# A change to a kernel

A Trainium2 kernel in raw Bass for eight cores. Each change is traced through the code before it is run; then its result is given, and at the end why.

## The inputs

From the reference program:

~~~python
kernel_name = 'mk_prb_d1_jaxref_1024_49d7ec'
~~~

The reference program's inputs, by name, type and shape, before any split over the cores:

~~~text
L0_attn_x: float32 [8, 2048, 1024]
L0_attn_norm_w: float32 [1024]
L0_attn_v_w: float32 [1024, 1024]
L0_attn_v_b: float32 [1024]
L0_attn_mx_w: float32 [3200, 1024]
L0_attn_mx_b: float32 [3200]
L0_attn_h_w: float32 [1024, 1024]
L0_attn_h_b: float32 [1024]
L0_attn_gamma: float32 [2, 128]
L0_attn_beta: float32 [2, 128]
L0_attn_alpha_rb: float32 [1, 128]
L0_attn_beta_rb: float32 [1, 128]
L0_attn_xproj_w: float32 [96, 1024]
L0_attn_dt_w: float32 [1024, 64]
L0_attn_dt_b: float32 [1024]
L0_attn_A_log: float32 [1024, 16]
L0_attn_D_p: float32 [1024]
L0_ffn_gate_w: float32 [1024, 64]
L0_ffn_shared_gate_w: float32 [1024, 1]
L0_ffn_shared_gate_up_w: float32 [1024, 4096]
L0_ffn_shared_down_w: float32 [2048, 1024]
L0_ffn_expert_gate_up_w: float32 [64, 1024, 1024]
L0_ffn_expert_down_w: float32 [64, 512, 1024]
~~~

## The kernel

This version passes the check below. Parts that the changes do not touch are left out, as marked.

~~~python
import numpy as np
import ml_dtypes
import concourse.bass as bass
import concourse.mybir as mybir
from concourse.bass import IndirectOffsetOnAxis
from concourse.bass_utils import run_bass_kernel_spmd
from contextlib import ExitStack
F32 = mybir.dt.float32
BF16 = mybir.dt.bfloat16
U32 = mybir.dt.uint32
AF = mybir.ActivationFunctionType
OP = mybir.AluOpType
AX = mybir.AxisListType
NCORES = 8
B, L, D = 8, 2048, 1024
# ... lines 16 to 18 left out
E = 64
CAP = 512
# ... lines 21 to 25 left out
NO = L // 128
DROP = 65536.0
def _host_arrays(inputs):
# ... lines 29 to 54 left out
    a["sel"] = np.tile(np.eye(32, dtype=f32), (3, 1)).astype(ml_dtypes.bfloat16)
# ... lines 56 to 67 left out
    a["identity"] = np.eye(128, dtype=f32)
    a["identity_bf"] = np.eye(128, dtype=ml_dtypes.bfloat16)
    a["ones_f"] = np.ones((128, 128), f32)
# ... lines 71 to 77 stand in the diff
    ang = np.arange(L, dtype=np.float64)[:, None] * freqs[None, :]
    a["cos2"] = asc(np.concatenate([np.cos(ang).T, np.cos(ang).T], 0).astype(f32))
    a["sin2"] = asc(np.concatenate([-np.sin(ang).T, np.sin(ang).T], 0).astype(f32))
    return a
class Region:
    def __init__(self, tensor, start, words):
        self.t, self.off, self.end = tensor, start, start + words
    def raw(self, words):
        a = self.t[:, self.off:self.off + words]
        self.off += (words + 15) & ~15
        assert self.off <= self.end, (self.off, self.end)
        return a
    def f32(self, *shape):
        a = self.raw(int(np.prod(shape)))
        return a.rearrange("p (a c) -> p a c", a=shape[0]) if len(shape) == 2 else a
    def u32(self, *shape):
        return self.raw(int(np.prod(shape))).bitcast(U32)
    def bf(self, *shape):
        n = int(np.prod(shape))
        a = self.raw((n + 1) // 2).bitcast(BF16)[:, :n]
        return a.rearrange("p (a c) -> p a c", a=shape[0]) if len(shape) == 2 else a
def build_program():
# ... lines 100 to 103 left out
    def S(name):
        if name not in sem_table:
            sem_table[name] = spare.pop(0) if spare else stk.enter_context(nc.semaphore(name))
        return sem_table[name]
    din = {}
    def dram_in(name, shape, dt=F32):
        din[name] = nc.dram_tensor(name, list(shape), dt, kind="ExternalInput").ap()
        return din[name]
    x_own = dram_in("x_own", (L, D))
    for i in range(NCORES):
        dram_in(f"xr{i}", (1024, 2048))
    for nm, shp in [
# ... lines 116 to 121 left out
        ("gate_w", (128, 8 * E)), ("sg_w", (128, 8)), ("sgu_w", (16 * 128, 8 * 256)), ("sdown_w", (ISH, D)),
# ... lines 123 to 135 stand in the diff
    xn_own_d = dram_t("xn_own_d", (L, D), BF16)
    xn2T_d = dram_t("xn2T_d", (D, L))
    base_d = dram_t("base_d", (L, D))
    rT_d = dram_t("rT_d", (D, L))
    mxT_d = dram_t("mxT_d", (D, L), BF16)
    v_d = dram_t("v_d", (L, D), BF16)
    gtab_d = dram_t("gtab_d", (E * CAP, 1), U32)
    out_all = dram_t("out_all", (E * CAP, D), BF16)
    L_d = dram_t("L_d", (D, L))
    psum = stk.enter_context(nc.psum_tensor("psum", [128, 4096], F32))
    pb = [psum[:, i * 512:(i + 1) * 512] for i in range(8)]
    AR = 50688
    ar = stk.enter_context(nc.sbuf_tensor("ar", [128, AR], F32))
    def small(name, shape, dt=F32):
        return stk.enter_context(nc.sbuf_tensor(name, list(shape), dt))
    consts = []
# ... lines 152 to 155 left out
    c_ident = const("identity", (128, 128))
# ... lines 157 to 176 left out
    norm_w = const("norm_w", (128, 8))
# ... lines 178 to 180 left out
    s_rstd = s_rs[:, 0:NO]
    s_s2 = s_rs[:, NO:2 * NO]
    s_rp1 = s_rs[:, 2 * NO:3 * NO]
    s_nmr = small("s_nmr", (128, NO))
    s_qg = small("s_qg", (128, 1))
    s_qb = small("s_qb", (128, 1))
    s_gx = small("s_gx", (128, NO * 8), U32)
# ... lines 188 to 191 left out
    A = Region(ar, 0, AR - 1024)
    s_onesf = A.f32(128)
    s_onesb = c_onesb[:, :]
    s_tri = A.bf(128)
    s_before = A.bf(7, 128)
    s_gate = A.f32(8, E)
    s_gwc = A.bf(8, E)
    s_sgw = A.bf(8)
# ... lines 200 to 203 left out
    s_xnT = A.bf(8, L)
    at_x2T = A.off
    s_x2T = A.bf(8, L)
    at_xc = A.off
    s_xc = [A.f32(8, 512) for _ in range(2)]
    at_x2c = A.off
    s_x2c = A.f32(8, 512)
    at_vw = A.off
    s_vw = A.bf(8, D)
# ... lines 213 to 225 stand in the diff
    s_dg = [A.f32(128) for _ in range(6)]
    s_m8 = A.f32(8, 8)
    s_m8o = A.f32(NO, 8)
    s_ixo = A.u32(NO * 8)
# ... lines 230 to 232 left out
    s_masko = A.bf(NO, E)
    s_bse = A.f32(E)
    s_e512 = A.f32(E)
    s_pf = s_rep
    s_V = Region(ar, at_xnb, NO * E).f32(NO, E)
    s_sc = [A.f32(E) for _ in range(2)]
    s_slot = A.f32(NO * 8)
    s_nb = A.f32(NO)
    s_e8 = Region(ar, at_dg + 512, NO * 8).f32(NO, 8)
    s_ws = A.f32(NO)
    s_sg = A.f32(NO)
# ... lines 244 to 249 stand in the diff
    s_sdw = o.bf(16, D)
    o = Region(ar, at_x2c, 4096)
    s_wgu = [o.bf(8, 256) for _ in range(4)]
# ... lines 253 to 275 stand in the diff
    turn = {}
    for what, i in SEQ:
        if what in ("XP", "V", "UP", "DN"):
# ... lines 279 to 284 left out
    UPN = {i: u for u, i in enumerate(UPS)}
    with nc.Block() as block:
# ... lines 287 to 289 left out
        def store_ln(s, i):
# ... lines 291 to 313 stand in the diff
            s.dma_start(out=s_before, in_=din["before"].rearrange("p (b c) -> p b c", b=7)).then_inc(S("const_in"), 16)
# ... lines 315 to 332 stand in the diff
                    if i >= 2:
                        s.wait_ge(S("pair_free"), turn["DN", i - 2] + 1)
                    s.dma_start(out=s_xb[i % 2], in_=x_own[i * 128:(i + 1) * 128, :]).then_inc(S(f"xb_in{i % 2}"), 16)
                    if i >= 1:
                        store_dn(s, i - 1)
            store_dn(s, NO - 1)
# ... lines 339 to 344 stand in the diff
        def _(g):
            g.dma_start(out=s_xt[0], in_=din["xr0"][0:128, :].rearrange("p (c t) -> p c t", c=8)).then_inc(S("xt_in0"), 16)
            g.dma_start(out=w_xp, in_=din["xproj_wT"].rearrange("(hc p) f -> p hc f", p=128)).then_inc(S("w_in"), 16)
# ... lines 348 to 357 stand in the diff
                if what == "R":
                    while loaded < min(64, 4 * i + 8):
                        if loaded >= 4:
                            g.wait_ge(S("r_pe"), loaded - 3)
                        b, q = divmod(loaded, 8)
# ... lines 363 to 374 stand in the diff
                elif what == "UP":
                    hf, f, sd = i
                    if hf == 0 and f == 0 and sd == 0:
                        g.wait_ge(S("v_pe"), NO)
                        g.wait_ge(S("xp_pe"), NXP)
                        g.dma_start(out=s_sdw, in_=din["sdown_w"].rearrange("(c p) d -> p c d", p=128)).then_inc(S("sdw_in"), 16)
                    u = 16 * hf + f + 3
                    if sd == 1 and 4 <= u < 32:
# ... lines 383 to 397 stand in the diff
            for h in range(8):
                mm = t.matmul(pb[6][:, 0:E], s_onesf, s_gate[:, h, :], start=(h == 0), stop=(h == 7))
            mm.then_inc(S("gm_pe"), 1)
# ... lines 401 to 425 stand in the diff
                        count_pe(t, i - 1)
                elif what == "XP":
                    n = turn[what, i]
# ... lines 429 to 436 stand in the diff
                    for h in range(8):
# ... lines 438 to 447 stand in the diff
                    t.wait_ge(S("xp_act"), i + 1)
                    for q in range(4):
                        n = turn[what, (i, q)]
                        free_pair(t, n)
                        for m in range(2):
                            mm = t.matmul(PAIR[n % 2][m][:, :], w_dt[0:64, 2 * q + m, :], s_dtin[0:64, i * 512:(i + 1) * 512],
                                          start=True, stop=True)
                        mm.then_inc(S("dt_pe"), 1)
# ... lines 456 to 467 left out
                elif what == "UP":
# ... lines 469 to 475 left out
                    for m in range(2):
                        for h in range(8):
                            mm = t.matmul(PAIR[n % 2][m][:, :], s_wgu[u % 4][:, h, m * 128:(m + 1) * 128], s_xnT[:, h, cols],
                                          start=(h == 0), stop=(h == 7))
                    mm.then_inc(S("up_pe"), 1)
                elif what == "DN":
# ... lines 482 to 486 left out
                    for d in range(2):
                        for f in range(16):
                            mm = t.matmul(PAIR[n % 2][d][:, :], s_act[:, f, (i % 8) * 128:(i % 8 + 1) * 128],
                                          s_sdw[:, f, d * 512:(d + 1) * 512], start=(f == 0), stop=(f == 15))
# ... lines 491 to 509 stand in the diff
                if what == "ST":
                    a.wait_ge(S("rr_dve"), i + 1)
                    c4 = slice(4 * i, 4 * i + 4)
                    a.activation(s_rs[:, 0:2 * NO].rearrange("p (a c) -> p a c", a=2)[:, :, c4], s_rr[:, :, c4], AF.Sqrt).then_inc(S("sq_act"), 1)
# ... lines 514 to 536 stand in the diff
                    a.wait_ge(S("xp_pe"), i + 1)
# ... lines 538 to 544 stand in the diff
                    for q in range(4):
# ... lines 546 to 549 left out
                        for m in range(2):
                            g8 = 2 * q + m
                            op = a.activation(s_xc[i % 2][:, g8, :], PAIR[n % 2][m][:, :], AF.Sigmoid, scale=-1.0,
                                              bias=s_ndtb[:, g8:g8 + 1])
# ... lines 554 to 571 left out
                elif what == "UP":
# ... lines 573 to 578 stand in the diff
                elif what == "DN":
                    a.wait_ge(S(f"xb_in{i % 2}"), 16 * (i // 2 + 1))
                    a.activation(s_xb[i % 2], s_xb[i % 2], AF.Identity, bias=s_nmr[:, i:i + 1],
                                 scale=s_rp1[:, i:i + 1]).then_inc(S("xb_act"), 1)
                elif what == "FW":
                    a.wait_ge(S("nb_dve"), 1)
                    for k in range(NO):
                        op = a.activation(s_e8[:, k, :], s_m8o[:, k, :], AF.Exp, bias=s_nb[:, k:k + 1],
                                          scale=s_rstd[:, k:k + 1], accum_out=s_ws[:, k:k + 1])
# ... lines 588 to 592 left out
        def _(v):
            chain = S("dve_chain")
            n = 0
            v.wait_ge(S("const_in"), 16 * NC)
            v.tensor_scalar(s_ndtb[:, :], dt_b[:, :], -1.0, None, OP.mult).then_inc(S("ndtb"), 1)
            v.tensor_scalar(s_qg[:, :], g0[:, :], sc128, None, OP.mult)
            v.tensor_scalar(s_qb[:, :], b0[:, :], sc128, None, OP.mult)
            v.tensor_scalar(s_e512, c_iota64[:, :], 512.0, None, OP.mult)
            v.wait_ge(S("gm_pe"), 1)
            v.scalar_tensor_tensor(s_gwc, pb[6][:, 0:E].unsqueeze(1).broadcast_to([128, 8, E]), -1.0 / D, s_gate,
                                   OP.mult, OP.add).then_inc(S("gwc"), 1)
# ... lines 604 to 612 stand in the diff
                        n += 1
                    v.wait_ge(chain, n)
                    c4 = slice(4 * i, 4 * i + 4)
                    mean = s_mv[:, c4, 0]
                    var = s_mv[:, c4, 1]
                    v.tensor_scalar(s_tmp[:, c4], var, EPS, None, OP.add).then_inc(chain, 1)
# ... lines 619 to 626 left out
                    v.tensor_scalar(s_tmp[:, c4], s_tmp[:, c4], EPS, None, OP.add).then_inc(chain, 1)
# ... lines 628 to 631 left out
                    v.tensor_scalar(s_rp1[:, c4], s_rstd[:, c4], 1.0, None, OP.add).then_inc(chain, 1)
# ... lines 633 to 656 stand in the diff
                    for j in range(8):
                        v.max(m8[:, j, :], pl[:, j * E:(j + 1) * E]).then_inc(chain, 1)
                    n += 8
                    v.wait_ge(chain, n)
                    for j in range(8):
                        v.match_replace(s_rep[:, j * E:(j + 1) * E], m8[:, j, :], pl[:, j * E:(j + 1) * E], -3e38).then_inc(chain, 1)
# ... lines 663 to 703 left out
                elif what == "DN":
# ... lines 705 to 707 left out
                    if i == 0:
                        v.wait_ge(S("sg_act"), 1)
                    if i >= 2:
                        v.wait_ge(S(f"bo_out{i % 2}"), 16 * (i // 2))
                    for d in range(2):
                        cols = slice(d * 512, (d + 1) * 512)
                        op = v.scalar_tensor_tensor(s_bo[i % 2][:, cols], PAIR[nn % 2][d][:, :], s_sg[:, i:i + 1],
# ... lines 715 to 744 stand in the diff
                        q = 8 * i + j
                        if j >= 2:
                            v.wait_ge(chain, n - 1)
                        v.scalar_tensor_tensor(s_sc[j % 2], c_iota64[:, :], s_ixf[:, q:q + 1], s_V[:, i, :],
                                               OP.is_equal, OP.mult, accum_out=s_slot[:, q:q + 1]).then_inc(chain, 1)
                        n += 1
                    v.wait_ge(chain, n)
                    v.tensor_copy(s_gx[:, 8 * i:8 * i + 8], s_slot[:, 8 * i:8 * i + 8]).then_inc(S("gx"), 1)
# ... lines 753 to 764 left out
    A = Region(ar, 0, AR - 1024)
# ... lines 766 to 769 left out
    s_xB = A.f32(1024)
# ... lines 771 to 778 stand in the diff
    s_eact = [A.bf(4, 512) for _ in range(2)]
# ... lines 780 to 785 stand in the diff
    PB, PC = psum[:, 0:1024], psum[:, 1024:2048]
    PG, PU, PT, PO = pb[4], pb[5], pb[6], pb[7]
    def scan_step(r):
        ph, q = divmod(r, 64)
        nn, g = divmod(q, 4)
        gh, c2 = divmod(ph, 2)
        return ph, c2, nn, g, (4 * gh + g) * NST + nn
    with nc.Block() as block:
        def load_uL(s, ph):
            gh, c2 = divmod(ph, 2)
            cols = slice(c2 * 1024, (c2 + 1) * 1024)
# ... lines 797 to 904 left out
        def _(s):
            for sem in of_first:
                s.sem_clear(sem)
            for half in range(2):
                if half:
                    s.wait_ge(S("gt_pe"), half)
                s.dma_start(out=s_gtraw, in_=gtab_d[half * 16384:(half + 1) * 16384, :].rearrange(
                    "(g i) x -> g (i x)", g=128)).then_inc(S("gt_in"), 16)
# ... lines 913 to 918 stand in the diff
# ... lines 919 to 924 left out
            gather(g, last, 0)
            for ex in range(E):
                if ex + 1 < E:
                    gather(g, last, ex + 1)
# ... lines 929 to 934 stand in the diff
# ... lines 935 to 937 left out
                t.transpose(PT[:, 0:128], s_gtraw.bitcast(F32), c_ident[:, :]).then_inc(S("gt_pe"), 1)
# ... lines 939 to 1000 left out
        def _(v):
# ... lines 1002 to 1004 left out
            for r in range(NU):
# ... lines 1006 to 1032 left out
                v.tensor_tensor(s_hy, s_hh, PC, OP.mult).then_inc(S("scan_hy"), 1)
# ... lines 1034 to 1036 left out
                    v.wait_ge(S("scan_cry"), 64 * (ph // 2 + 1))
# ... lines 1038 to 1064 stand in the diff
    s_xh = [A.f32(512) for _ in range(2)]
# ... lines 1066 to 1069 left out
    s_snm = A.f32(NO)
# ... lines 1071 to 1089 stand in the diff
    PU, PH, PC, PT = pb[4], pb[5], pb[6], pb[7]
    NP1 = 36
    TBN = [0]
    for ib in range(NO):
        TBN.append(TBN[-1] + (2 if ib >= 8 else 1))
    ORDER = []
    for G in range(5):
# ... lines 1097 to 1105 left out
    with nc.Block() as block:
        def load_g(s, G):
            s.dma_start(out=s_mxT[0], in_=mxT_d.rearrange("(g p) t -> p g t", p=128)[
                :, :, G * 512:(G + 1) * 512]).then_inc(S("mxg_in"), 16)
        def store(s, q):
            i, d = divmod(q, 2)
            s.wait_ge(S("fin"), q + 1)
            s.dma_start(out=y_out[i * 128:(i + 1) * 128, d * 512:(d + 1) * 512], in_=s_o[q % 2]).then_inc(S(f"y_out{q % 2}"), 16)
# ... lines 1114 to 1121 stand in the diff
            s.dma_start(out=s_bs[1][0:1, :], in_=din["hb_row"][:, 512:1024]).then_inc(S("brow_in"), 16)
            for cc in range(4):
                if cc:
                    s.wait_ge(S("rot"), 4 * cc)
                s.dma_start(out=s_csn, in_=din["cos2"][:, cc * 512:(cc + 1) * 512]).then_inc(S("cs_in"), 16)
                s.dma_start(out=s_sn2, in_=din["sin2"][:, cc * 512:(cc + 1) * 512]).then_inc(S("cs_in"), 16)
# ... lines 1128 to 1134 left out
            for what, i in ORDER:
# ... lines 1136 to 1147 left out
                elif what == "UH":
                    if i == 0:
                        s.wait_ge(S("b3_in"), 48)
                    for d in range(2):
# ... lines 1152 to 1154 left out
                        cols = slice(d * 512, (d + 1) * 512)
# ... lines 1156 to 1164 left out
                s.wait_ge(S(f"y_out{p}"), 16 * 16)
# ... lines 1166 to 1173 stand in the diff
            last = g.to_reg(E * CAP - 1)
            g.wait_ge(S("p1_pe"), NP1)
            for q in range(3):
                g.memset(s_crow[q], 0.0).then_inc(S("crow_zero"), 1)
# ... lines 1178 to 1426 left out
        before = np.zeros((128, 7, 128), ml_dtypes.bfloat16)
# ... lines 1428 to 1434 left out
~~~

## The check

Each version is built for the chip and then run in the instruction-level simulator with its race detector on. The run must end, and the outputs must be finite and agree with the reference within bounds. A version can fail by a data race, a semaphore race, a deadlock, NaN or inf, wrong values, a read of memory that it has not written, or a refusal by the build. The simulator fills memory that was never written with NaN and refuses most reads of bytes that still belong to an earlier tile.

## Change 1, to the kernel above

~~~diff
--- before.py
+++ after.py
@@ -71,7 +71,8 @@
     a["ones_bf"] = np.ones((128, 128), ml_dtypes.bfloat16)
     a["tri_excl_bf"] = np.triu(np.ones((128, 128), f32), 1).astype(ml_dtypes.bfloat16)
     a["diagmask_bf"] = np.triu(np.full((128, 128), -1e30, f32), 1).astype(ml_dtypes.bfloat16)
-    a["tokid"] = (np.arange(NO)[None, :] * 128 + np.arange(128)[:, None]).astype(np.uint32)
+    a["iota_bf"] = np.broadcast_to(np.arange(32, dtype=f32), (128, 32)).astype(ml_dtypes.bfloat16)
+    a["row1"] = np.arange(1, 129, dtype=f32).reshape(128, 1)
     a["iota64_row"] = np.broadcast_to(np.arange(64, dtype=f32), (128, 64)).copy()
     half = ZDIM // 2
     freqs = np.exp(np.arange(half, dtype=np.float64) * (-np.log(10000.0) / half))
@@ -123,13 +124,12 @@
         ("egu_w", (E, D, 2 * IEXP)), ("edown_w", (E, IEXP, D)),
         ("identity", (128, 128)), ("ones_f", (128, 128)),
         ("iota64_row", (128, 64)), ("mxb_row", (1, MXF)), ("hb_row", (1, D)),
-        ("cos2", (128, L)), ("sin2", (128, L)), ("cpool", (128, 8)),
+        ("cos2", (128, L)), ("sin2", (128, L)), ("cpool", (128, 8)), ("row1", (128, 1)),
     ]:
         dram_in(nm, shp)
     for nm, shp in [("tri_excl_bf", (128, 128)), ("ones_bf", (128, 128)), ("identity_bf", (128, 128)), ("diagmask_bf", (128, 128)),
-                    ("before", (128, 7 * 128)), ("sel", (96, 32))]:
+                    ("before", (128, 7 * 128)), ("iota_bf", (128, 32)), ("sel", (96, 32))]:
         dram_in(nm, shp, BF16)
-    dram_in("tokid", (128, NO), U32)
     y_out = nc.dram_tensor("y", [L, D], F32, kind="ExternalOutput").ap()
     def dram_t(name, shape, dt=F32):
         return nc.dram_tensor(name, list(shape), dt).ap()
@@ -213,13 +213,14 @@
     s_xt = [A.bf(8, 256) for _ in range(4)]
     at_xn = A.off
     s_xn = [A.f32(D) for _ in range(3)]
-    s_xn += [Region(ar, at_vw + q * D, D).f32(D) for q in range(4)]
+    s_xn += [Region(ar, at_xc + q * D, D).f32(D) for q in range(8)]
+    NX = len(s_xn)
     at_xnb = A.off
     s_xnb = [A.bf(D) for _ in range(2)]
     s_bn = [A.f32(2, 6) for _ in range(2)]
     s_mv = A.f32(NO, 2)
-    s_tok = A.u32(NO)
-    s_none = A.u32(E * CAP // 128)
+    s_row1 = A.f32(1)
+    s_iotab = A.bf(32)
     s_rr = A.f32(2, NO)
     s_tmp = A.f32(NO)
     at_dg = A.off
@@ -244,6 +245,15 @@
     s_bcs = [A.f32(512) for _ in range(2)]
     s_vo = [a.bitcast(BF16) for a in s_bcs]
     s_s1 = [Region(ar, at_dg, 512).f32(512), s_gate.rearrange("p h e -> p (h e)")]
+    o = Region(ar, at_xn, 3072)
+    s_oh = []
+    for _ in range(2):
+        s_oh.append((o.bf(32, 16), o.bf(32, 32), o.bf(32, 32), o.bf(32, 16)))
+    s_tab = Region(ar, at_xn + 256, 1024).f32(1024)
+    o = Region(ar, at_xn, 2048)
+    s_rnd, s_hif = [o.f32(NO, E) for _ in range(2)]
+    s_hi = Region(ar, at_dg, 512).bf(NO, E)
+    s_lo = s_gate.rearrange("p h e -> p (h e)").bitcast(BF16).rearrange("p (k e) -> p k e", k=NO)
     o = Region(ar, at_xc, 8192)
     s_act = o.bf(16, 1024)
     o = Region(ar, at_x2T, 8192)
@@ -253,23 +263,23 @@
     o = Region(ar, at_vw, 4096)
     s_xb = [o.f32(D) for _ in range(2)]
     s_bo = [o.f32(D) for _ in range(2)]
-    late = [(s_onesf, "ones_f"), (s_tri, "tri_excl_bf"), (s_tok, "tokid")]
+    late = [(s_onesf, "ones_f"), (s_tri, "tri_excl_bf"), (s_row1, "row1"), (s_iotab, "iota_bf")]
     NC = len(consts) + len(late) + 2
     SEQ = []
     SEQ += [("ST", 0), ("ST", 1), ("LN", 0), ("R", 0), ("ST", 2), ("LN", 1), ("R", 1), ("ST", 3), ("LN", 2), ("LN", 3)]
-    SEQ += [("XP", tc) for tc in range(4)] + [("G", 0)]
+    SEQ += [("P", 0)] + [("XP", tc) for tc in range(4)] + [("G", 0)]
     main = []
     for tc in range(4):
         main += [("DT", tc)] + [("V", 4 * tc + i) for i in range(4)]
     for hf in range(2):
         main += [("UP", (hf, f, s)) for f in range(16) for s in range(2)]
         main += [("DN", 8 * hf + k) for k in range(8)]
-    side = [("R", g) for g in range(2, 16)] + [("FB", 0)] + [("F", k) for k in range(NO)] + [("FW", 0)]
-    due = [3 * (g + 1) for g in range(14)] + [44] + [46 + k for k in range(NO)] + [64]
+    side = [(3 * (g + 1), ("R", g + 2)) for g in range(14)] + [(44, ("FB", 0))] + [(46 + k, ("F", k)) for k in range(NO)]
+    side += [(1 + n // 2, ("T", divmod(n, NO))) for n in range(2 * NO)] + [(64, ("FW", 0))]
+    side.sort(key=lambda d: d[0])
     for i, m in enumerate(main):
-        while side and due[0] <= i:
-            SEQ.append(side.pop(0))
-            due.pop(0)
+        while side and side[0][0] <= i:
+            SEQ.append(side.pop(0)[1])
         SEQ.append(m)
     assert not side
     PAIR = [(pb[1], pb[2]), (pb[3], pb[4])]
@@ -291,23 +301,23 @@
             cols = slice(i * 512, (i + 1) * 512)
             s.wait_ge(S("x2_dve"), 8 * (i + 1))
             s.dma_start(out=xn2T_d.rearrange("(h p) t -> p h t", p=128)[:, :, cols], in_=s_x2c).then_inc(S("x2_out"), 16)
-            if i < 2:
-                s.wait_ge(S("xnT_act"), i + 1)
-                for h in range(2):
-                    s.dma_start(out=s_xc[i][:, :, h * 256:(h + 1) * 256],
-                                in_=din["xr0"][(2 * (i + 2) + h) * 128:(2 * (i + 2) + h + 1) * 128, :].rearrange(
-                                    "p (c t) -> p c t", c=8)).then_inc(S(f"xc_in{i}"), 16)
+        def load_x(s, i):
+            for k in range(4 * i, 4 * i + 4):
+                if k >= NX:
+                    s.wait_ge(S("ln_pe"), 8 * ((k - NX) // 4 + 1))
+                s.dma_start(out=s_xn[k % NX], in_=x_own[k * 128:(k + 1) * 128, :]).then_inc(S(f"x_in{k % NX}"), 16)
         def store_dn(s, k):
             s.wait_ge(S("pair_free"), turn["DN", k] + 1)
             s.dma_start(out=base_d[k * 128:(k + 1) * 128, :], in_=s_bo[k % 2]).then_inc(S(f"bo_out{k % 2}"), 16)
         def count_pe(t, i):
             t.wait_ge(S("r_mask"), i + 1)
             if i == 2:
-                t.wait_ge(S("x2_dve"), 32)
+                t.wait_ge(S("sg_act"), 1)
             t.matmul(pb[0][:, :], s_before[:, i // 2 - 1, :], s_mask[i % 2], start=(i == 2), stop=(i == 15)).then_inc(S("cnt_pe"), 1)
         @block.sync
         def _(s):
-            for tt, src in consts:
+            load_x(s, 0)
+            for tt, src in consts[0::2]:
                 s.dma_start(out=tt[:, :], in_=src).then_inc(S("const_in"), 16)
             for tt, nm in late:
                 s.dma_start(out=tt, in_=din[nm]).then_inc(S("const_in"), 16)
@@ -315,18 +325,17 @@
             s.dma_start(out=s_gate, in_=din["gate_w"].rearrange("p (h e) -> p h e", h=8)).then_inc(S("const_in"), 16)
             for what, i in SEQ:
                 if what == "ST":
-                    for k in range(4 * i, 4 * i + 4):
-                        if k >= 7:
-                            s.wait_ge(S("xn_act"), k - 6)
-                        s.dma_start(out=s_xn[k % 7], in_=x_own[k * 128:(k + 1) * 128, :]).then_inc(S(f"x_in{k % 7}"), 16)
-                    if i == 0:
-                        for q in range(2):
-                            for h in range(2):
-                                s.dma_start(out=s_xc[q][:, :, h * 256:(h + 1) * 256],
-                                            in_=din["xr0"][(2 * q + h) * 128:(2 * q + h + 1) * 128, :].rearrange(
-                                                "p (c t) -> p c t", c=8)).then_inc(S(f"xc_in{q}"), 16)
+                    if i:
+                        load_x(s, i)
                 elif what == "LN":
                     store_ln(s, i)
+                elif what == "T" and i[1] == NO - 1:
+                    h = i[0]
+                    s.wait_ge(S("tab_dve"), h + 1)
+                    for e in range(8):
+                        s.dma_start(out=gtab_d.rearrange("(g e p i) x -> e p g (i x)", g=8, e=8, p=16)[e][:, 4 * h:4 * h + 4, :],
+                                    in_=s_tab.bitcast(U32).rearrange("p (g c) -> p g c", g=4)[
+                                        e * 16:(e + 1) * 16, :, e * 32:(e + 1) * 32]).then_inc(S("tab_out"), 16)
                 elif what == "DN":
                     if i == 0:
                         s.wait_ge(S("v_pe"), NO)
@@ -339,6 +348,7 @@
             for p in range(2):
                 s.wait_ge(S(f"bo_out{p}"), 16 * 8)
             s.wait_ge(S("x2_out"), 16 * 4)
+            s.wait_ge(S("tab_out"), 16 * 16)
             for p in range(2):
                 s.wait_ge(S(f"xno_out{p}"), 16 * 8)
         @block.gpsimd
@@ -348,10 +358,6 @@
             g.dma_start(out=w_dt[0:64], in_=din["dt_wT"].rearrange("r (c f) -> r c f", c=8)).then_inc(S("w_in"), 16)
             g.dma_start(out=s_sgw, in_=din["sg_w"]).then_inc(S("w_in"), 16)
             g.dma_start(out=w_vb[0:1], in_=din["v_b"]).then_inc(S("w_in"), 16)
-            last = g.to_reg(E * CAP - 1)
-            g.memset(s_none, L).then_inc(S("none_set"), 1)
-            g.wait_ge(S("none_set"), 1)
-            g.dma_start(out=gtab_d.rearrange("(p i) x -> p (i x)", p=128), in_=s_none).then_inc(S("none_out"), 16)
             g.wait_ge(S("const_in"), 16 * NC)
             loaded = 1
             for n, (what, i) in enumerate(SEQ):
@@ -363,12 +369,14 @@
                         g.dma_start(out=s_xt[loaded % 4], in_=din[f"xr{b}"][q * 128:(q + 1) * 128, :].rearrange(
                             "p (c t) -> p c t", c=8)).then_inc(S(f"xt_in{loaded % 4}"), 16)
                         loaded += 1
-                elif what == "LN" and i == 3:
-                    g.wait_ge(S("xn_act"), NO)
-                    g.dma_start(out=s_vw, in_=din["v_wT"].rearrange("(c p) d -> p c d", p=128)).then_inc(S("vw_in"), 16)
+                elif what == "LN":
+                    g.wait_ge(S("x2_dve"), 8 * (i + 1))
+                    g.tensor_copy(s_x2T[:, :, i * 512:(i + 1) * 512], s_x2c).then_inc(S("x2T_set"), 1)
+                    if i == 0:
+                        g.dma_start(out=s_vw, in_=din["v_wT"].rearrange("(c p) d -> p c d", p=128)).then_inc(S("vw_in"), 16)
                 elif what == "DT" and i == 0:
                     g.wait_ge(S("x2_out"), 16 * 4)
-                    g.wait_ge(S("x2_act"), 4)
+                    g.wait_ge(S("x2T_set"), 4)
                     for u in range(4):
                         g.dma_start(out=s_wgu[u], in_=din["sgu_w"][u * 128:(u + 1) * 128, :].rearrange(
                             "p (c f) -> p c f", c=8)).then_inc(S(f"wgu_in{u}"), 16)
@@ -383,15 +391,6 @@
                         g.wait_ge(S("up_pe"), 2 * (u - 3))
                         g.dma_start(out=s_wgu[u % 4], in_=din["sgu_w"][(u % 16) * 128:(u % 16 + 1) * 128, :].rearrange(
                             "p (c f) -> p c f", c=8)).then_inc(S(f"wgu_in{u % 4}"), 16)
-                elif what == "F":
-                    g.wait_ge(S("gx"), i + 1)
-                    if i == 0:
-                        g.wait_ge(S("none_out"), 16)
-                    for j in range(8):
-                        g.indirect_dma_start(gtab_d, IndirectOffsetOnAxis(s_gx[:, 8 * i + j:8 * i + j + 1], 0),
-                                             s_tok[:, i:i + 1], None, bounds_check=last,
-                                             oob_is_err=False).then_inc(S("gtab_out"), 16)
-            g.wait_ge(S("gtab_out"), 128 * NO)
         @block.tensor
         def _(t):
             t.wait_ge(S("const_in"), 16 * NC)
@@ -401,25 +400,36 @@
             for what, i in SEQ:
                 if what == "ST":
                     if i >= 2:
-                        t.wait_ge(S("x2_dve"), 8 * (i - 1))
-                    for k in range(4):
-                        for m in range(3):
-                            n = 12 * i + 3 * k + m
-                            t.wait_ge(S("dg_act"), n + 1)
-                            t.matmul(pb[3 * (i % 2) + m][:, k * 128:(k + 1) * 128], s_onesf, s_dg[n % 6],
-                                     start=True, stop=True).then_inc(S("bc_pe"), 1)
+                        t.wait_ge(S("s2_act"), i - 1)
+                    for k in range(4 * i, 4 * i + 4):
+                        t.wait_ge(S("dg_act"), k + 1)
+                        t.matmul(pb[5 * (i % 2)][:, (k % 4) * 128:(k % 4 + 1) * 128], s_onesf, s_dg[k % 6],
+                                 start=True, stop=True).then_inc(S("bc_pe"), 1)
+                elif what == "LN":
+                    t.wait_ge(S("xn_act"), 4 * (i + 1))
+                    for h in range(8):
+                        n = 8 * i + h
+                        if n >= 4:
+                            t.wait_ge(S("xnT_act"), n - 3)
+                            t.wait_ge(S("x2_dve"), n - 3)
+                        for k in range(4):
+                            mm = t.transpose(pb[1 + n % 4][:, k * 128:(k + 1) * 128],
+                                             s_xn[(4 * i + k) % NX][:, h * 128:(h + 1) * 128], c_ident[:, :])
+                        mm.then_inc(S("ln_pe"), 1)
                 elif what == "R":
                     if i < 2:
                         t.wait_ge(S("gwc"), 1)
                     else:
-                        t.wait_ge(S("r_mask"), i - 1)
+                        t.wait_ge(S("r_mask"), i)
+                    if i == 1:
+                        t.wait_ge(S("r_mask"), 1)
                     for q in range(4):
                         c = 4 * i + q
                         t.wait_ge(S(f"xt_in{c % 4}"), 16 * (c // 4 + 1))
                         for sub in range(2):
                             j = 2 * q + sub
                             for h in range(8):
-                                mm = t.matmul(pb[6 + i % 2][:, j * E:(j + 1) * E], s_xt[c % 4][:, h, sub * 128:(sub + 1) * 128],
+                                mm = t.matmul(pb[7][:, j * E:(j + 1) * E], s_xt[c % 4][:, h, sub * 128:(sub + 1) * 128],
                                               s_gwc[:, h, :], start=(h == 0), stop=(h == 7))
                         mm.then_inc(S("r_pe"), 1)
                     if i >= 3:
@@ -429,8 +439,9 @@
                     if i == 0:
                         t.wait_ge(S("w_in"), 16 * 4)
                         t.wait_ge(S("x2_dve"), 32)
+                        t.wait_ge(S("xnT_act"), 32)
                     free_pair(t, n)
-                    t.wait_ge(S("x2_act"), i + 1)
+                    t.wait_ge(S("x2T_set"), i + 1)
                     a, b = PAIR[n % 2]
                     for h in range(8):
                         t.matmul(a[0:64, :], w_xp[:, h, 0:64], s_x2T[:, h, i * 512:(i + 1) * 512], start=(h == 0), stop=(h == 7))
@@ -438,10 +449,11 @@
                         mm = t.matmul(b[0:96, :], w_xp[:, h, 64:160], s_x2T[:, h, i * 512:(i + 1) * 512], start=(h == 0), stop=(h == 7))
                     mm.then_inc(S("xp_pe"), 1)
                 elif what == "G":
-                    t.wait_ge(S("xnT_act"), 4)
+                    t.wait_ge(S("xnT_act"), 32)
+                    t.wait_ge(S("x2_dve"), 32)
                     for k in range(NO):
                         for h in range(8):
-                            mm = t.matmul(pb[5][:, k:k + 1], s_xnT[:, h, k * 128:(k + 1) * 128], s_sgw[:, h:h + 1],
+                            mm = t.matmul(pb[0][:, k:k + 1], s_xnT[:, h, k * 128:(k + 1) * 128], s_sgw[:, h:h + 1],
                                           start=(h == 0), stop=(h == 7))
                     mm.then_inc(S("g_pe"), 1)
                 elif what == "DT":
@@ -491,19 +503,40 @@
                     mm.then_inc(S("dn_pe"), 1)
                 elif what == "FB":
                     count_pe(t, 15)
+                elif what == "P":
+                    t.wait_ge(S("r_mask"), 2)
+                    t.wait_ge(S("x2_dve"), 32)
                     for k in range(NO):
-                        if k == 0:
-                            t.wait_ge(S("sg_act"), 1)
-                        if k == 8:
-                            t.wait_ge(S("base_dve"), 1)
-                        out = pb[5 if k < 8 else 0][:, (k % 8) * E:(k % 8 + 1) * E]
+                        out = pb[5 + k // 8][:, (k % 8) * E:(k % 8 + 1) * E]
                         mm = t.matmul(out, s_tri, s_masko[:, k, :], start=True, stop=(k == 0))
                         for j in range(k):
                             mm = t.matmul(out, s_onesb, s_masko[:, j, :], start=False, stop=(j == k - 1))
                         if k % 8 == 7:
                             mm.then_inc(S("pos_pe"), 1)
+                elif what == "T":
+                    h, k = i
+                    n = NO * h + k
+                    hi, lo, lov, hik = s_oh[n % 2]
+                    t.wait_ge(S("oh_dve"), n + 1)
+                    if h and k == 0:
+                        t.wait_ge(S("tab_dve"), h)
+                    if k == 0:
+                        for b in range(2):
+                            t.matmul(pb[5 + b], hi[:, 0:8, :].rearrange("p e c -> p (e c)"), hik.rearrange("p e c -> p (e c)"),
+                                     start=True, stop=False)
+                    for g in range(4):
+                        out = psum[:, 2560 + g * 256:2560 + (g + 1) * 256]
+                        e8 = slice(8 * g, 8 * g + 8)
+                        mm = t.matmul(out, hi[:, e8, :].rearrange("p e c -> p (e c)"), lov[:, e8, :].rearrange("p e c -> p (e c)"),
+                                      start=False, stop=False)
+                        if k:
+                            mm = t.matmul(out, hik[:, e8, :].rearrange("p e c -> p (e c)"),
+                                          lo[:, e8, :].rearrange("p e c -> p (e c)"), start=False, stop=(k == NO - 1 and g % 2 == 1))
+                    mm.then_inc(S("tab_pe"), 1)
         @block.scalar
         def _(a):
+            for tt, src in consts[1::2]:
+                a.dma_start(out=tt[:, :], in_=src).then_inc(S("const_in"), 16)
             a.wait_ge(S("const_in"), 16 * NC)
             a.activation(s_expA[:, :], A_log[:, :], AF.Exp)
             for what, i in SEQ:
@@ -514,23 +547,27 @@
                     a.wait_ge(S("stat"), i + 1)
                     for k in range(4):
                         kt = 4 * i + k
-                        for m, st in enumerate((s_rstd, s_nmr, s_s2)):
-                            n = 3 * kt + m
-                            if n >= 6:
-                                a.wait_ge(S("bc_pe"), n - 5)
-                            a.activation(s_dg[n % 6], c_ident[:, :], AF.Identity, scale=st[:, kt:kt + 1]).then_inc(S("dg_act"), 1)
+                        if kt >= 6:
+                            a.wait_ge(S("bc_pe"), kt - 5)
+                        a.activation(s_dg[kt % 6], c_ident[:, :], AF.Identity, scale=s_s2[:, kt:kt + 1]).then_inc(S("dg_act"), 1)
                         if kt >= 2:
                             a.wait_ge(S(f"xno_out{kt % 2}"), 16 * (kt // 2))
-                        a.activation(s_xnb[kt % 2], s_xn[kt % 7], AF.Identity, bias=s_nmr[:, kt:kt + 1],
+                        a.activation(s_xnb[kt % 2], s_xn[kt % NX], AF.Identity, bias=s_nmr[:, kt:kt + 1],
+                                     scale=s_rstd[:, kt:kt + 1]).then_inc(S("xnb_act"), 1)
+                        a.wait_ge(S("xnb_act"), kt + 1)
+                        a.activation(s_xn[kt % NX], s_xn[kt % NX], AF.Identity, bias=s_nmr[:, kt:kt + 1],
                                      scale=s_rstd[:, kt:kt + 1]).then_inc(S("xn_act"), 1)
-                        a.wait_ge(S("xn_act"), kt + 1)
                         a.dma_start(out=xn_own_d[kt * 128:(kt + 1) * 128, :], in_=s_xnb[kt % 2]).then_inc(S(f"xno_out{kt % 2}"), 16)
                 elif what == "LN":
                     cols = slice(i * 512, (i + 1) * 512)
-                    a.wait_ge(S("xnT_dve"), i + 1)
-                    a.copy(s_xnT[:, :, cols], s_xc[i % 2]).then_inc(S("xnT_act"), 1)
-                    a.wait_ge(S("x2_dve"), 8 * (i + 1))
-                    a.copy(s_x2T[:, :, cols], s_x2c).then_inc(S("x2_act"), 1)
+                    a.wait_ge(S("bc_pe"), 4 * (i + 1))
+                    if i >= 2:
+                        a.wait_ge(S("x2_dve"), 8 * (i - 1))
+                    a.copy(s_bcs[i % 2], pb[5 * (i % 2)][:, :]).then_inc(S("s2_act"), 1)
+                    for h in range(8):
+                        n = 8 * i + h
+                        a.wait_ge(S("ln_pe"), n + 1)
+                        a.copy(s_xnT[:, h, cols], pb[1 + n % 4][:, :]).then_inc(S("xnT_act"), 1)
                 elif what == "XP":
                     n = turn[what, i]
                     pa = PAIR[n % 2][0]
@@ -538,7 +575,7 @@
                     a.copy(s_dtin[0:64, i * 512:(i + 1) * 512], pa[0:64, :]).then_inc(S("xp_act"), 1)
                 elif what == "G":
                     a.wait_ge(S("g_pe"), 1)
-                    a.activation(s_sg, pb[5][:, 0:NO], AF.Sigmoid).then_inc(S("sg_act"), 1)
+                    a.activation(s_sg, pb[0][:, 0:NO], AF.Sigmoid).then_inc(S("sg_act"), 1)
                 elif what == "DT":
                     if i == 0:
                         a.wait_ge(S("pair_free"), NXP)
@@ -573,6 +610,8 @@
                     n = turn[what, i]
                     u = UPN[i]
                     a.wait_ge(S("up_pe"), u + 1)
+                    if u == 0:
+                        a.wait_ge(S("tab_pe"), 2 * NO)
                     if u >= 2:
                         a.wait_ge(S("pair_free"), turn["UP", UPS[u - 2]] + 1)
                     a.activation(s_s1[u % 2], PAIR[n % 2][0][:, :], AF.Silu).then_inc(S("up_act"), 1)
@@ -604,9 +643,9 @@
             for what, i in SEQ:
                 if what == "ST":
                     for k in range(4 * i, 4 * i + 4):
-                        v.wait_ge(S(f"x_in{k % 7}"), 16 * (k // 7 + 1))
+                        v.wait_ge(S(f"x_in{k % NX}"), 16 * (k // NX + 1))
                         for m in range(2):
-                            v.bn_stats(s_bn[k % 2][:, m, :], s_xn[k % 7][:, m * 512:(m + 1) * 512]).then_inc(chain, 1)
+                            v.bn_stats(s_bn[k % 2][:, m, :], s_xn[k % NX][:, m * 512:(m + 1) * 512]).then_inc(chain, 1)
                         n += 2
                         v.wait_ge(chain, n)
                         v.bn_aggr(s_mv[:, k, :], s_bn[k % 2]).then_inc(chain, 1)
@@ -633,24 +672,17 @@
                     n += 1
                     v.scalar_tensor_tensor(s_nmr[:, c4], mean, -1.0, s_rstd[:, c4], OP.mult, OP.mult).then_inc(S("stat"), 1)
                 elif what == "LN":
-                    x = s_xc[i % 2]
-                    v.wait_ge(S(f"xc_in{i % 2}"), 32 * (i // 2 + 1))
-                    v.wait_ge(S("bc_pe"), 12 * (i + 1))
-                    bk = 3 * (i % 2)
-                    wide = [pb[bk + m][:, :].unsqueeze(1).broadcast_to([128, 8, 512]) for m in range(2)]
-                    v.tensor_tensor(x, x, wide[0], OP.mult).then_inc(chain, 1)
-                    n += 1
-                    v.wait_ge(chain, n)
-                    v.tensor_tensor(x, x, wide[1], OP.add).then_inc(S("xnT_dve"), 1)
-                    v.wait_ge(S("xnT_dve"), i + 1)
+                    v.wait_ge(S("s2_act"), i + 1)
                     if i:
                         v.wait_ge(S("x2_out"), 16 * i)
-                        v.wait_ge(S("x2_act"), i)
+                        v.wait_ge(S("x2T_set"), i)
                     for h in range(8):
-                        v.scalar_tensor_tensor(s_x2c[:, h, :], x[:, h, :], norm_w[:, h:h + 1], pb[bk + 2][:, :],
+                        n8 = 8 * i + h
+                        v.wait_ge(S("ln_pe"), n8 + 1)
+                        v.scalar_tensor_tensor(s_x2c[:, h, :], pb[1 + n8 % 4][:, :], norm_w[:, h:h + 1], s_bcs[i % 2],
                                                OP.mult, OP.mult).then_inc(S("x2_dve"), 1)
                 elif what == "R":
-                    pl = pb[6 + i % 2]
+                    pl = pb[7]
                     m8 = s_m8 if i >= 2 else s_m8o[:, 8 * i:8 * i + 8, :]
                     mask = s_mask[i % 2] if i >= 2 else s_masko[:, 8 * i:8 * i + 8, :]
                     v.wait_ge(S("r_pe"), 4 * (i + 1))
@@ -715,30 +747,80 @@
                                                     s_xb[i % 2][:, cols], OP.mult, OP.add)
                     op.then_inc(S("pair_free"), 1)
                 elif what == "FB":
-                    for p in range(2):
-                        v.wait_ge(S(f"xno_out{p}"), 16 * 8)
                     v.wait_ge(S("cnt_pe"), 14)
                     v.reduce_sum(s_bse, pb[0][:, :].rearrange("p (j e) -> p e j", j=8), AX.X).then_inc(S("base_dve"), 1)
                     v.tensor_copy(s_ixf, s_ixo).then_inc(chain, 1)
                     n += 1
                     v.wait_ge(S("base_dve"), 1)
                     for b in range(2):
-                        pos = pb[5 if b == 0 else 0][:, :].rearrange("p (j e) -> p j e", j=8)
                         pf = s_pf.rearrange("p (j e) -> p j e", j=8)
                         V = s_V[:, 8 * b:8 * b + 8, :]
-                        v.wait_ge(S("pos_pe"), b + 1)
                         v.wait_ge(chain, n)
-                        v.tensor_tensor(pf, pos, s_bse.unsqueeze(1).broadcast_to([128, 8, E]), OP.add).then_inc(chain, 1)
+                        v.tensor_tensor(pf, V, s_bse.unsqueeze(1).broadcast_to([128, 8, E]), OP.add).then_inc(chain, 1)
                         n += 1
                         v.wait_ge(chain, n)
                         v.tensor_scalar(pf, pf, float(CAP), DROP, OP.is_ge, OP.mult).then_inc(chain, 1)
                         n += 1
                         v.wait_ge(chain, n)
-                        v.tensor_tensor(pf, pf, pos, OP.add).then_inc(chain, 1)
+                        v.tensor_tensor(V, pf, V, OP.add).then_inc(chain, 1)
                         n += 1
                         v.wait_ge(chain, n)
-                        v.tensor_tensor(V, pf, s_e512.unsqueeze(1).broadcast_to([128, 8, E]), OP.add).then_inc(chain, 1)
+                        v.tensor_tensor(V, V, s_e512.unsqueeze(1).broadcast_to([128, 8, E]), OP.add).then_inc(chain, 1)
                         n += 1
+                elif what == "P":
+                    for p in range(2):
+                        v.wait_ge(S(f"xno_out{p}"), 16 * 8)
+                    for b in range(2):
+                        v.wait_ge(S("pos_pe"), b + 1)
+                        v.tensor_copy(s_V[:, 8 * b:8 * b + 8, :], pb[5 + b].rearrange("p (j e) -> p j e", j=8)).then_inc(chain, 1)
+                    n += 2
+                    v.wait_ge(S("xn_act"), NO)
+                    v.wait_ge(chain, n)
+                    v.tensor_scalar(s_rnd, s_V, -15.5, 1.0 / 32.0, OP.add, OP.mult).then_inc(chain, 1)
+                    n += 1
+                    v.wait_ge(chain, n)
+                    v.tensor_scalar(s_rnd, s_rnd, 12582912.0, None, OP.add).then_inc(chain, 1)
+                    n += 1
+                    v.wait_ge(chain, n)
+                    v.tensor_scalar(s_hif, s_rnd, -12582912.0, None, OP.add).then_inc(chain, 1)
+                    n += 1
+                    v.wait_ge(chain, n)
+                    v.scalar_tensor_tensor(s_lo, s_hif, -32.0, s_V, OP.mult, OP.add).then_inc(chain, 1)
+                    v.tensor_scalar(s_rnd, s_masko, -100.0, 100.0, OP.mult, OP.add).then_inc(chain, 1)
+                    n += 2
+                    v.wait_ge(chain, n)
+                    v.tensor_tensor(s_hi, s_hif, s_rnd, OP.add).then_inc(chain, 1)
+                    n += 1
+                    v.wait_ge(chain, n)
+                elif what == "T":
+                    h, k = i
+                    q = NO * h + k
+                    hi, lo, lov, hik = s_oh[q % 2]
+                    e32 = slice(32 * h, 32 * h + 32)
+                    if q >= 2:
+                        v.wait_ge(S("tab_pe"), q - 1)
+                    if h and k == 0:
+                        v.wait_ge(S("tab_out"), 16 * 8)
+                    v.tensor_tensor(hi, s_hi[:, k, e32].unsqueeze(2).broadcast_to([128, 32, 16]),
+                                    s_iotab[:, 0:16].unsqueeze(1).broadcast_to([128, 32, 16]), OP.is_equal).then_inc(chain, 1)
+                    v.tensor_tensor(lo, s_lo[:, k, e32].unsqueeze(2).broadcast_to([128, 32, 32]),
+                                    s_iotab[:, 0:32].unsqueeze(1).broadcast_to([128, 32, 32]), OP.is_equal).then_inc(chain, 1)
+                    n += 2
+                    v.wait_ge(chain, n)
+                    v.tensor_scalar(hik, hi, 128.0 * k, None, OP.mult).then_inc(chain, 1)
+                    n += 1
+                    v.wait_ge(chain, n)
+                    v.tensor_scalar(lov, lo, s_row1[:, 0:1], None, OP.mult).then_inc(S("oh_dve"), 1)
+                    if k == NO - 1:
+                        tb = psum[:, 2560:3584]
+                        v.wait_ge(S("tab_pe"), q + 1)
+                        v.tensor_scalar(s_tab, tb, 0.0, float(L + 1), OP.is_equal, OP.mult).then_inc(chain, 1)
+                        n += 1
+                        v.wait_ge(chain, n)
+                        v.scalar_tensor_tensor(s_tab, tb, -1.0, s_tab, OP.add, OP.add).then_inc(chain, 1)
+                        n += 1
+                        v.wait_ge(chain, n)
+                        v.tensor_copy(s_tab.bitcast(U32), s_tab).then_inc(S("tab_dve"), 1)
                 elif what == "F":
                     v.wait_ge(chain, n)
                     for j in range(8):
@@ -771,8 +853,10 @@
     s_hh = A.f32(1024)
     s_hy = A.f32(1024)
     s_mxo = A.bf(1024)
+    at_wg = A.off
     s_wg = [A.bf(8, 1024) for _ in range(3)]
     s_wd = [A.bf(4, 1024) for _ in range(2)]
+    at_braw = A.off
     s_braw = [A.bf(4, 1024) for _ in range(2)]
     s_bufT = [A.bf(8, 512) for _ in range(2)]
     s_es1 = [A.f32(512) for _ in range(2)]
@@ -780,6 +864,9 @@
     s_eout = [A.bf(1024) for _ in range(3)]
     s_gtraw = A.u32(128)
     s_gtT = A.u32(256)
+    w_r = Region(ar, at_wg + 4096, 4096).bf(8, 1024)
+    w_z = Region(ar, at_wg + 8192, 512).bf(8, 128)
+    s_mxT = [Region(ar, at_braw, 2048).bf(8, 512), Region(ar, at_wg + 8704, 2048).bf(8, 512)]
     NU = 4 * E
     of_first = [sem for name, sem in sem_table.items()
                 if name.rstrip("0123") not in ("xt_in", "w_in", "vw_in", "wgu_in", "sdw_in", "gtab_out", "none_out")]
@@ -913,6 +1000,14 @@
             load_uL(s, 0)
             for ph in range(1, 4):
                 load_uL(s, ph)
+            mxv = mxT_d.rearrange("(g p) t -> p g t", p=128)
+            s.wait_ge(S("mx_out"), 16 * 12)
+            for tc in range(2):
+                if tc == 0:
+                    s.wait_ge(S("et_pe"), 4 * (E - 1))
+                else:
+                    s.wait_ge(S("eg_pe"), 8 * (E - 1))
+                s.dma_start(out=s_mxT[tc], in_=mxv[:, :, tc * 512:(tc + 1) * 512]).then_inc(S(f"mxT_in{tc}"), 16)
         @block.gpsimd
         def _(g):
             last = g.to_reg(L - 1)
@@ -929,6 +1024,10 @@
                 if 2 <= ex + 1 < E:
                     load_wg(g, ex + 1)
                 load_wd(g, ex)
+            mw = din["mx_wT"].rearrange("(c p) f -> p c f", p=128)
+            g.wait_ge(S("eg_pe"), 8 * (E - 1))
+            g.dma_start(out=w_z, in_=mw[:, :, D:D + 128]).then_inc(S("wz_in"), 16)
+            g.dma_start(out=w_r, in_=mw[:, :, D + 128:2 * D + 128]).then_inc(S("wr_in"), 16)
         @block.tensor
         def _(t):
             for half in range(2):
@@ -1038,27 +1137,27 @@
                 v.wait_ge(S("scan_hy"), r + 1)
                 v.tensor_tensor(s_ya[:, g, :], s_ya[:, g, :], s_hy, OP.add).then_inc(S("scan_ya"), 1)
             gated(v, NU - 1)
-    A = Region(ar, 0, AR)
+    A = Region(ar, 0, at_wg + 4096)
     w_u = A.bf(8, 1024)
     w_hx = A.bf(8, 1024)
     w_h = A.bf(8, 1024)
-    s_mxT = [A.bf(8, 512)]
     s_vv = A.bf(16, 1024)
     s_qT = A.bf(L)
     s_kT = A.bf(L)
     s_aT = A.bf(L)
-    s_bT = A.bf(L)
-    s_rp = [A.f32(512) for _ in range(3)]
-    s_b3 = A.bf(2 * D)
+    s_crow = [Region(ar, at_wg + 4096 + 2048 * q, 2048).bf(4, 1024) for q in range(3)]
+    A = Region(ar, at_wg + 10752, at_braw - at_wg - 10752)
     at_at = A.off
     s_at = A.bf(16, 512)
+    s_rp = [A.f32(512) for _ in range(3)]
+    A = Region(ar, at_braw + 2048, AR - at_braw - 2048)
+    s_bT = A.bf(L)
+    s_b3 = A.bf(2 * D)
     at_p32 = A.off
     s_p32 = A.f32(L)
     s_pbf = A.bf(L)
     at_hro = A.off
     s_hro = A.bf(8, 512)
-    at_crow = A.off
-    s_crow = [A.bf(4, 1024) for _ in range(3)]
     s_wdg = A.bf(8, 128)
     s_bs = [A.f32(512) for _ in range(2)]
     at_xh = A.off
@@ -1071,19 +1170,15 @@
     s_sum = A.f32(NO)
     s_rsm = A.f32(NO)
     o = Region(ar, at_at, 4096)
-    s_mxT.append(o.bf(8, 512))
     s_rst = [o.f32(512) for _ in range(3)]
     s_z1 = o.f32(512)
     o = Region(ar, at_p32, 2048)
     s_csn = o.f32(512)
     s_sn2 = o.f32(512)
     s_t1b = o.f32(512)
-    o = Region(ar, at_crow, 6144)
-    w_z = o.bf(8, 128)
-    w_r = o.bf(8, 1024)
     s_brow = Region(ar, at_hro, 2 * D).f32(2 * D)
     s_bhi = Region(ar, at_xh, 3 * D).bf(3, 2 * D)
-    for name in ["wz_in", "wr_in", "wu_in", "crow_in0", "crow_in1", "crow_in2"]:
+    for name in ["wu_in", "crow_in0", "crow_in1", "crow_in2"]:
         S(name)
     spare += of_first
     SB = psum[:, 0:2048]
@@ -1114,8 +1209,6 @@
         @block.sync
         def _(s):
             mxv = mxT_d.rearrange("(g p) t -> p g t", p=128)
-            for tc in range(2):
-                s.dma_start(out=s_mxT[tc], in_=mxv[:, :, tc * 512:(tc + 1) * 512]).then_inc(S(f"mxT_in{tc}"), 16)
             s.dma_start(out=s_brow[0:1, 0:D], in_=din["mxb_row"][:, 0:D]).then_inc(S("brow_in"), 16)
             s.dma_start(out=s_brow[0:1, D:2 * D], in_=din["mxb_row"][:, 2 * D + 128:3 * D + 128]).then_inc(S("brow_in"), 16)
             s.dma_start(out=s_bs[0][0:1, :], in_=din["hb_row"][:, 0:512]).then_inc(S("brow_in"), 16)
@@ -1166,8 +1259,6 @@
         @block.gpsimd
         def _(g):
             mw = din["mx_wT"].rearrange("(c p) f -> p c f", p=128)
-            g.dma_start(out=w_z, in_=mw[:, :, D:D + 128]).then_inc(S("wz_in"), 16)
-            g.dma_start(out=w_r, in_=mw[:, :, D + 128:2 * D + 128]).then_inc(S("wr_in"), 16)
             g.dma_start(out=w_u, in_=mw[:, :, 0:D]).then_inc(S("wu_in"), 16)
             g.dma_start(out=w_hx, in_=mw[:, :, 2 * D + 128:3 * D + 128]).then_inc(S("wu_in"), 16)
             g.dma_start(out=w_h, in_=din["h_wT"].rearrange("(c p) d -> p c d", p=128)).then_inc(S("wu_in"), 16)
~~~

### Trace

1. Hunks in order.
 - Host and DRAM inputs: `tokid` becomes `iota_bf` and `row1`.
 - Buffers: `s_xn` has 11 slots (3 at `at_xn`, 8 over `s_xc`). `s_oh`, `s_tab`, `s_rnd`, `s_hif`, `s_hi` and `s_lo` overlay `at_xn`, `at_dg` and `s_gate`.
 - `late` has four entries. `SEQ` gains `P` and 32 `T` items.
 - Sync: `load_x`, half the constants, `tab_out` stores. GpSimd: `x2T` copy, early `s_vw`, indirect scatters removed.
 - Tensor: banks 0 and 5 for `s2`, 1 to 4 for LN transposes, 7 for R, 5 and 6 for P and T, 0 for G.
 - Scalar and Vector follow these. The next block preloads `w_z`, `w_r` and two `s_mxT`. The last block is laid out again.

2. `load_x`: is a slot overwritten too early? k=11 (slot 0) waits `ln_pe` 8, the end of LN 0, which read token 0. k=14 (slot 3) also waits 8, for token 3. k=15 (slot 4) waits 16, for token 4 in LN 1. LN 0 precedes ST 2 and LN 1 precedes ST 3 in `SEQ`, so the waits are reachable.

3. In-place normalisation. Scalar waits `stat`, so bn_stats has finished; it writes `s_xnb`, waits `xnb_act` kt+1, then rewrites `s_xn`. PE waits `xn_act` 4(i+1) before its transposes. For `s_dg`, kt=6 waits `bc_pe` 1, the matmul that read slot 0; kt=15 waits 10, the matmul of kt=9, same slot. Each reuse has its own count.

4. LN banks. n=0..3 use banks 1..4. n=4 waits `xnT_act` 1 and `x2_dve` 1, so both readers of bank 1 have finished; n=31 waits 28 on both. XP 0 then waits 32 on both before banks 1 to 4 become `PAIR`. PE writes are ordered against reads.

5. Do the two readers themselves collide? Scalar's `a.copy(s_xnT[:, h, cols], pb[1 + n % 4][:, :])` and Vector's `scalar_tensor_tensor` on `pb[1 + n8 % 4]` both wait only for `ln_pe` n+1. Nothing orders them. The Trainium skill's PSUM page says two engines on one bank and quadrant collide even when both read. That is a real hazard on silicon. Neither read alters data, so no read-write dependence is lost; whether this check reports read against read is not shown. This remains open.

6. `s2` banks. ST 2 overwrites bank 0 after `s2_act` 1, the copy out. `s_bcs[0]` is rewritten at LN 2 after `x2_dve` 8, its last reader in LN 0. P on PE waits `x2_dve` 32, which follows `s2_act` 4, so bank 5 is free. Bank 6 held the gate mean, read before `gwc`.

7. GpSimd copy of `s_x2c`. It waits `x2_dve` 8(i+1); Vector waits `x2_out` 16i and `x2T_set` i before rewriting. GpSimd touches SBUF only, as its engine requires. `s_wgu` over `at_x2c` waits `x2_out` 64 and `x2T_set` 4. `s_vw` no longer shares bytes with `s_xn`, so its early load is free. GpSimd meets LN 0 before R 0, and LN does not need `xt` loads, so no cycle forms.

8. R in one bank. R 1 waits `r_mask` 1 and R i waits `r_mask` i. The tail of Vector's R is left out, but the old two-bank rotation relied on the same count covering reads of a bank.

9. P overlays. `s_V` covers the 1024 words of `s_xnb`; Vector waits 128 on both `xno_out` semaphores. `s_rnd` and `s_hif` cover slots 0 and 1, last read by LN 2 and LN 3; `pos_pe` follows those transposes on PE. `s_hi` lies on `s_dg`, whose `bc_pe` 16 precedes `s2_act` 4. `s_lo` lies on `s_gate`, already read by the mean matmuls and `s_gwc`. Chain waits separate the dependent Vector operations.

10. Arithmetic. V=0 gives -0.484, rounded to 0; V=31 gives 0.484, also 0; V=32 gives 0.516, hence 1. `lo` is 0..31. An unselected expert has hi+100 and matches nothing. `lov` reaches 128 and `hik` 1920, both exact in bf16. The sum is token+1. Empty cells become -1+2049=2048=L, which the gather skips. Tokens dropped because of the base now occupy a slot, but their `s_slot` still carries DROP, so their rows are unused.

11. T matmuls. Each output is 128 by 256; g=0,1 lie in bank 5 and g=2,3 in bank 6. At k=0 `hik` is 0, so the `start=True` matmul writes zeros over each whole bank and sets its bits; the rest accumulate. The final `stop` on odd g falls once per bank for each h. T(0,0) follows P's reads through `oh_dve`; T(1,0) waits `tab_dve` 1. Only one start per bank is used for each h, so no partial sum is cleared.

12. T buffers. One set is 256+512+512+256=1536 words, two sets 3072, the size of the three slots. q=2 waits `tab_pe` 1. `s_tab` (words 256..1280) lies on set 0; at q=15, `tab_pe` 16 says its matmuls ended. q=16 waits `tab_out` 128, exactly eight stores. Sync has only LN items before T(0,15), so the stores issue.

13. The store's split is 8·8·16·32=32768 entries, and diagonal block e yields [16,4,32] on both sides. Sync waits `tab_out` 256 before the block ends, replacing the removed `gtab_out` wait. `u==0` of UP waits `tab_pe` 32 before `s_s1` overwrites `s_hi` and `s_lo`.

14. FB and G. FB reads `s_V`, written in P, with chain waits between in-place updates. Bank 0 passes from G to the count through `sg_act`; G itself waits `x2_dve` 32. Constants on two queues add up to 16·NC, with `len(late)` counted.

15. Preloads. Expert 63 uses `s_wg[0]` and `s_braw[1]`; `w_r`, `w_z` and `s_mxT[1]` lie in `s_wg[1]` and `s_wg[2]`, and `s_mxT[0]` in `s_braw[0]`. The waits `eg_pe` 504 and `et_pe` 252 mean 63 experts, if the left-out code counts 8 and 4 each. Columns 0..1023 need phases 0 and 2, hence 12 of an apparent 16 stores through the single `s_mxo`. The lines issuing `mx_out` are left out.

16. Last block. `at_braw` is at_wg+12288+4096. The middle region is 16384-10752=5632 words; 4096+1536 fills it exactly. `s_crow` overlaps `w_r`, `w_z` and `s_mxT[1]`, and its memset waits `p1_pe` 36. Names loaded by GpSimd stay outside the cleared set: `wz_in`, `wr_in` and `mxT_in` are created after `of_first`.

17. No certain failure emerges. The riskiest new access for data is `s_tab` over set 0, closed by `v.wait_ge(S("tab_out"), 16 * 8)`. The standing doubt is the read-read sharing of banks 1 to 4, followed by the unseen counts in the middle block. The forecast is a pass, with a PSUM conflict report as the main alternative.

Verdict before the run: it passes the check (chance of passing: 66 in 100).

### Result

The version failed with a data race.

~~~text
PsumBankConflict: PSUM bank conflict (core 0): DVE READ(psum) and the earlier Activation READ(psum) both use PSUM bank 1, partitions 0-31, and nothing orders them: the earlier instruction is Activation instruction #47 and engine DVE is only synchronized with Activation instructions through #46.
Prior Instruction I-4456 : ACT TensorCopy out=[dt.bfloat16@ar_set+8224:[[101376, 128], [1, 512]]] in=[dt.float32@psum_set+512:[[4096, 128], [1, 512]]]  update:S[xnT_act]++1
Current Instruction I-5082 : DVE TensorScalarPtr out=[dt.float32@ar_set+28688:[[50688, 128], [1, 512]]] in=[dt.float32@psum_set+512:[[4096, 128], [1, 512]], dt.float32@s_norm_w_set:[[8, 128], [1, 1]], dt.float32@ar_set+48400:[[50688, 128], [1, 512]]] op0=AluOpType.mult reverse0=False op1=AluOpType.mult reverse1=False apply_transpose=False is_tensor_scalar_addr=False is_scalar_tensor_tensor=True is_tensor_tensor_scan=False negate_second_output=False  update:S[x2_dve]++1
~~~

## Trying a fix

Step 5 found it: both reads of `pb[1 + n % 4]` follow only `ln_pe`. Activation #47 reads bank 1 for `xnT_act`; DVE, synchronised through #46, reads it for `x2_dve`. Vector must also wait for `xnT_act` n8 + 1; `x2_dve` n - 3 already guards reuse.

~~~diff
--- before.py
+++ after.py
@@ -680,4 +680,5 @@
                         n8 = 8 * i + h
                         v.wait_ge(S("ln_pe"), n8 + 1)
+                        v.wait_ge(S("xnT_act"), n8 + 1)
                         v.scalar_tensor_tensor(s_x2c[:, h, :], pb[1 + n8 % 4][:, :], norm_w[:, h:h + 1], s_bcs[i % 2],
                                                OP.mult, OP.mult).then_inc(S("x2_dve"), 1)
~~~

Scalar copies bank 1 + n % 4, then Vector reads it; the next transposes there wait for both readers. Scalar's LN waits only for `x2_dve` counts of finished chunks, and its own `ln_pe` counts need Vector at least four tiles back, so no cycle forms. No buffer moves. The main remaining risk is a second fault that the first hid, in the table matmuls or in the preloads, whose counts rest partly on left-out lines. Chance of passing: 70 in 100.

The patched version passed the check.

The patched version passed, so ordering the two reads removes the reported conflict and no second fault showed; it was not run on a chip. The patch cures the fault. It gives up the overlap of both reads of one tile. Vector's `ln_pe` wait is now implied by `xnT_act`. The forecast's "Scalar's LN waits only for `x2_dve` counts" leaves out `bc_pe` 4(i+1), which also closes no cycle.

## Why change 1 failed

The rule that decides the case is in the Trainium skill's PSUM page: two engines that access one bank and quadrant at the same time collide, reads against reads included. A shared wait on the matmul that fills the bank gives its readers no order among themselves.

Before the change, VectorE alone read the PSUM banks in the LN item, and ScalarE's copies there took SBUF.

A chip can be harmed too: the page measured ScalarE-read with VectorE-read raising `PSUM_COLLISION` when streams overlap, with mostly wrong data for colliding readers.

The trace in hindsight. Step 5 cited the right rule for the pair. It then left the matter open because "whether this check reports read against read is not shown", and step 17 forecast a pass. The check as printed names a data race but not PSUM bank conflicts; the run settles the doubt, since it reports a PSUM bank conflict between two reads as a data race. The cited page already included reads against reads, so the pair should have weighed against a pass. Step 5's "Neither read alters data, so no read-write dependence is lost" applied an ordinary memory rule to a place where simultaneous access is itself the error.

Step 4's "PE writes are ordered against reads" is true but covers only two of the three pairs of engines on the bank: PE with ScalarE and PE with VectorE, not ScalarE with VectorE.

Two smaller statements are wrong, without effect on the result. Step 12's "Sync has only LN items before T(0,15)" leaves out the ST items, whose `load_x` waits for `ln_pe`; step 2 had found those waits reachable. Step 16 counts `mxT_in` among the "Names loaded by GpSimd", but the sync engine issues the `s_mxT` loads.

To carry over. When a change gives a PSUM bank a second reader on another engine, look for waits that order the two reads, directly or through another engine. A shared wait on the producing matmul does not order them, and two unordered reads of one bank and quadrant are a conflict.
